# A change to a kernel

A Trainium2 kernel in raw Bass for eight cores. Each change is traced through the code before it is run; then its result is given, and at the end why.

## The inputs

From the reference program:

~~~python
kernel_name = 'mk_prb_d1_jaxref_1024_a08d0b'
def setup_inputs(seed: int = 0):
    np.random.seed(seed)
    _w = jnp.asarray
    def _L0_attn_setup():
        import jax, jax.numpy as jnp
        import numpy as np
        NUM_HEADS = 16
        PAD_ID = 0.0
        key = jax.random.key(seed)
        ks = jax.random.split(key, 9)
        B, T, C = (2, 2048, 1024)
        x = jax.random.normal(ks[0], (B, T, C), dtype=jnp.float32)
        lim = (6.0 / (C + C)) ** 0.5
        def w(k):
            return jax.random.uniform(k, (C, C), dtype=jnp.float32, minval=-lim, maxval=lim)
        def b(k):
            return jax.random.uniform(k, (C,), dtype=jnp.float32)
        return {'x': x, 'wq_w': w(ks[1]), 'wq_b': b(ks[2]), 'wk_w': w(ks[3]), 'wk_b': b(ks[4]), 'wv_w': w(ks[5]), 'wv_b': b(ks[6]), 'wo_w': w(ks[7]), 'wo_b': b(ks[8])}
    _L0_attn_in = _L0_attn_setup()
    def _L0_ffn_setup():
        import jax, jax.numpy as jnp
        import numpy as np
        B, S, D_MODEL, D_HIDDEN = (4, 2048, 1024, 4096)
        def act_quant(x):
            scale = 127.0 / jnp.clip(jnp.max(jnp.abs(x), axis=-1, keepdims=True), 1e-05)
            return jnp.clip(jnp.round(x * scale), -128, 127) / scale
        def weight_quant(w):
            scale = 1.0 / jnp.clip(jnp.mean(jnp.abs(w)), 1e-05)
            return jnp.clip(jnp.round(w * scale), -1, 1) / scale
        def bit_linear(x, w):
            xq = x + jax.lax.stop_gradient(act_quant(x) - x)
            wq = w + jax.lax.stop_gradient(weight_quant(w) - w)
            return jnp.einsum('bsd,hd->bsh', xq, wq)
        def depthwise_conv1d(x_bcl, w, b):
            y = jax.lax.conv_general_dilated(x_bcl, w, window_strides=(1,), padding=[(1, 1)], dimension_numbers=('NCH', 'OIH', 'NCH'), feature_group_count=x_bcl.shape[1])
            return y + b[None, :, None]
        key = jax.random.key(seed)
        ks = jax.random.split(key, 5)
        lim1 = 1.0 / np.sqrt(D_MODEL)
        lim2 = 1.0 / np.sqrt(D_HIDDEN)
        limc = 1.0 / np.sqrt(3.0)
        return {'x': jax.random.normal(ks[0], (B, S, D_MODEL), dtype=jnp.float32), 'w1': jax.random.uniform(ks[1], (D_HIDDEN, D_MODEL), jnp.float32, -lim1, lim1), 'conv_w': jax.random.uniform(ks[2], (D_HIDDEN, 1, 3), jnp.float32, -limc, limc), 'conv_b': jax.random.uniform(ks[3], (D_HIDDEN,), jnp.float32, -limc, limc), 'w2': jax.random.uniform(ks[4], (D_MODEL, D_HIDDEN), jnp.float32, -lim2, lim2)}
    _L0_ffn_in = _L0_ffn_setup()
    _d = {
        "L0_attn_x": _L0_attn_in["x"],
        "L0_attn_wq_w": _L0_attn_in["wq_w"],
        "L0_attn_wq_b": _L0_attn_in["wq_b"],
        "L0_attn_wk_w": _L0_attn_in["wk_w"],
        "L0_attn_wk_b": _L0_attn_in["wk_b"],
        "L0_attn_wv_w": _L0_attn_in["wv_w"],
        "L0_attn_wv_b": _L0_attn_in["wv_b"],
        "L0_attn_wo_w": _L0_attn_in["wo_w"],
        "L0_attn_wo_b": _L0_attn_in["wo_b"],
        "L0_ffn_w1": _L0_ffn_in["w1"],
        "L0_ffn_conv_w": _L0_ffn_in["conv_w"],
        "L0_ffn_conv_b": _L0_ffn_in["conv_b"],
        "L0_ffn_w2": _L0_ffn_in["w2"],
    }
    _x0 = _d["L0_attn_x"]
    _d["L0_attn_x"] = jax.random.normal(jax.random.fold_in(jax.random.key(seed), 1), (8, 2048, 1024), dtype=_x0.dtype)
    del _x0
    return _d
~~~

## The kernel

This version passes the check below. Parts that the changes do not touch are left out, as marked.

~~~python
import numpy as np
import ml_dtypes
from contextlib import ExitStack
import concourse.bass as bass
import concourse.mybir as mybir
from concourse.bass_utils import run_bass_kernel_spmd
from concourse.alu_op_type import AluOpType as OP
F32 = mybir.dt.float32
BF16 = mybir.dt.bfloat16
AF = mybir.ActivationFunctionType
AX = mybir.AxisListType.X
T, C, H, DH, DF = 2048, 1024, 16, 64, 4096
NT = T // 128
NCH = C // 128
NJC = DF // 128
NHP = H // 2
QB = 512
NQB = T // QB
# ... lines 19 to 26 left out
NP = 5
NB1 = 4
def _build():
    nc = bass.Bass("TRN2", target_bir_lowering=False)
    def din(name, shape, dt=F32):
# ... lines 32 to 38 stand in the diff
    bv_d = din("bv", (128, 8)); bob_d = din("bob", (128, C))
    cwe_d = din("cwe", (128, 192)); ones128_d = din("ones128", (128, 128))
    idf_d = din("identf", (128, 128))
    idb_d = din("identb", (128, 128), BF16)
    out_d = nc.dram_tensor("out", [T, C], F32, kind="ExternalOutput").ap()
    w1q_d = nc.dram_tensor("w1q_stage", [NJC, 128, 1024], BF16, kind="Internal").ap()
    w2q_d = nc.dram_tensor("w2q_stage", [DF, C], BF16, kind="Internal").ap()
    res_d = nc.dram_tensor("res_stage", [T, C], F32, kind="Internal").ap()
    st = ExitStack()
    E = st.enter_context
    semn, cnt = {}, {}
    def sem(name):
        if name not in semn:
            semn[name] = E(nc.semaphore(name))
            cnt[name] = 0
        return semn[name]
# ... lines 55 to 57 left out
    def val(name):
        sem(name); return cnt[name]
    identf = E(nc.sbuf_tensor("identf_s", [128, 128], F32))
    identb = E(nc.sbuf_tensor("identb_s", [128, 128], BF16))
    ones128 = E(nc.sbuf_tensor("ones128_s", [128, 128], F32))
# ... lines 63 to 70 left out
    keep = E(nc.sbuf_tensor("keep", [128, 16], F32))
# ... lines 72 to 82 left out
    tiny = E(nc.sbuf_tensor("tiny", [128, 16], F32))
# ... lines 84 to 89 left out
    A = att.enter_context
    xnT = A(nc.sbuf_tensor("xnT", [128, NCH * 2048], BF16))
    xnTv = xnT.ap().rearrange("p (c t) -> p c t", c=NCH)
    wv_sb = A(nc.sbuf_tensor("wv_sb", [128, 2 * 4096], BF16))
    wqk = A(nc.sbuf_tensor("wqk", [128, 4 * 1024], BF16))
# ... lines 95 to 99 left out
    qbuf = A(nc.sbuf_tensor("qbuf", [128, 2 * 1024], BF16))
    kT = A(nc.sbuf_tensor("kroll", [128, 2 * 2048], BF16))
    kTv = kT.ap().rearrange("p (s t) -> p s t", s=2)
    qz = A(nc.sbuf_tensor("qz", [128, 4 * 1024], BF16))
    v_sb = A(nc.sbuf_tensor("v_sb", [128, NT * H * 65], BF16))
    v_v = v_sb.ap().rearrange("p (t h d) -> p t h d", t=NT, h=H)
    probs = A(nc.sbuf_tensor("probs", [128, NP * 1024], BF16))
    cn = A(nc.sbuf_tensor("cn", [128, 2 * 512], BF16))
    cnv = cn.ap().rearrange("p (s q d) -> p s q d", s=2, q=4)
    psV = A(nc.psum_tensor("psV", [128, 1024], F32))
    psQ = A(nc.psum_tensor("psQ", [128, 1024], F32))
    psS = A(nc.psum_tensor("psS", [128, 2048], F32))
# ... lines 112 to 114 left out
    def w_src(ch):
        if ch < W1CH:
            r, h = ch // 4, ch % 4
            return w1_d[r * 128:(r + 1) * 128, h * 1024:(h + 1) * 1024]
        return w2_d[(ch - W1CH) * 128:(ch - W1CH + 1) * 128, :]
    NW = W1CH + W2CH
    NIT = NHP * NQB
    NSTEP = NIT * NT
    jobs = []
# ... lines 124 to 130 stand in the diff
    for n in range(NT):
        strm_items += [("w", ch) for ch in range(5 * n, min(5 * n + 5, NW))]
# ... lines 133 to 141 stand in the diff
    ready_x, ready_m = {}, 0
    acc = 0.0
    for kind, n in strm_items:
        for part in range(parts[kind]):
            pos = acc + weight[kind] * part / parts[kind]
            i = free_steps[int(pos / total_w * len(free_steps))]
            step_strm[i].append((kind, n, part))
            if kind == "x" and part == 3:
                ready_x[n] = i
            if kind == "m" and part == 0:
# ... lines 152 to 194 stand in the diff
    jobs.append(("t", NIT - 1, 0))
    jidx = {j: n for n, j in enumerate(jobs)}
    NJOB = len(jobs)
    J_QKV = max(n for n, j in enumerate(jobs) if j[0] in "kqv") + 1
    J_X = max(n for n, j in enumerate(jobs) if j[0] == "x") + 1
    pv_at = {i: [] for i in range(-1, NSTEP + 1)}
    for g in range(NSTEP):
        late = {0: 2, 1: 1, 2: 1}.get(g % NT, 0)
        pv_at[g + 1 + late].append(g)
# ... lines 204 to 210 stand in the diff
        return strm[:, b * 1024:(b + 1) * 1024]
    def a_sync(q):
        for i in range(NT):
            b = i % 8
            if i >= 8:
# ... lines 216 to 218 left out
        def z_store(ch):
            b = ch % 2
            q.wait_ge(sem("wqv"), ch + 1)
            src = qbuf[:, b * 1024:(b + 1) * 1024]
            if ch < W1CH:
                r, h = ch // 4, ch % 4
# ... lines 225 to 227 left out
            else:
                dst = w2q_d[(ch - W1CH) * 128:(ch - W1CH + 1) * 128, :]
            q.dma_start(out=dst, in_=src).then_inc(sem(f"wqst{b}"), 16)
        for n, (kind, m) in enumerate(loads):
# ... lines 232 to 236 left out
                        in_=src).then_inc(sem(f"sm_l{b}"), 16)
            if n >= 4 and loads[n - 4][0] == "z":
                z_store(loads[n - 4][1])
        for ch in range(NW - 4, NW):
            z_store(ch)
# ... lines 242 to 255 stand in the diff
            g.wait_ge(sem("pq_pe"), jidx[("q", 4 * (hp - 2) + 3, 0)] + 1)
            g.dma_start(out=wqk[:, o + 1024:o + 2048], in_=wk_d[hp]).then_inc(
                sem(f"wk_l{hp % 2}"), 16)
            g.dma_start(out=wqk[:, o:o + 1024], in_=wq_d[hp]).then_inc(
                sem(f"wq_l{hp % 2}"), 16)
    on("gpsimd", a_gload)
    def a_scalar_consts(s):
        s.dma_start(out=identb[:], in_=idb_d[:]).then_inc(sem("cstb"), 16)
# ... lines 264 to 267 left out
        ]:
            s.dma_start(out=dst, in_=src).then_inc(sem("cst"), 16)
    on("scalar", a_scalar_consts)
    CST = 16 * 8
    def a_scalar(s):
# ... lines 273 to 287 left out
        def tile_evac(i):
            for half in range(2):
                n = 2 * i + half
                s.wait_ge(sem("ln_t"), n + 1)
                s.activation(out=xnTv[:, 4 * half:4 * half + 4, i * 128:(i + 1) * 128],
# ... lines 293 to 295 left out
        for i in range(NT):
# ... lines 297 to 299 left out
        tile_evac(NT - 1)
        for i in range(NSTEP):
            s.wait_ge(sem("p_s"), i + 1)
            if i >= NP:
                s.wait_ge(sem("p_pv"), i - NP + 1)
            s.activation(out=probs[:, (i % NP) * 1024:(i % NP + 1) * 1024],
                         in_=psS[:, (i % 2) * 1024:(i % 2 + 1) * 1024],
                         func=AF.Exp, scale=0.125, bias=-B0).then_inc(sem("p_e"), 1)
# ... lines 308 to 314 stand in the diff
            for half in range(2):
                n = 2 * i + half
                if n >= 4:
                    t.wait_ge(sem("ln_e"), n - 3)
                for j in range(4):
                    c = 4 * half + j
                    mm = t.matmul(psS[:, (n % 4) * 512 + j * 128:(n % 4) * 512 + (j + 1) * 128],
                                  qbuf[:, b * 1024 + c * 128:b * 1024 + (c + 1) * 128],
                                  identb[:], start=True, stop=True)
                mm.then_inc(sem("ln_t"), 1)
        def piece(job, p):
            kind, a, b = job
            if p == 0 and jidx[job] >= 2:
                t.wait_ge(sem("pq_ev"), jidx[job] - 1)
            ps = slot(job)
            if kind == "k":
                if p == 0:
                    t.wait_ge(sem(f"wk_l{a % 2}"), 16 * (a // 2 + 1))
                    if a == 0:
                        t.wait_ge(sem("ln_e"), 8 * (b + 1))
                o = (a % 2) * 2048 + 1024 + p * 128
                mm = t.matmul(ps, wqk[:, o:o + 128], xnTv[:, p, b * 512:(b + 1) * 512],
                              start=(p == 0), stop=(p == 7))
            elif kind == "q":
                hp, qb = a // NQB, a % NQB
                if p == 0:
                    t.wait_ge(sem(f"wq_l{hp % 2}"), 16 * (hp // 2 + 1))
                    if hp == 0:
                        t.wait_ge(sem("ln_e"), 8 * (qb + 1))
                o = (hp % 2) * 2048 + p * 128
                mm = t.matmul(ps, wqk[:, o:o + 128], xnTv[:, p, qb * 512:(qb + 1) * 512],
                              start=(p == 0), stop=(p == 7))
            elif kind == "v":
                if p == 0:
# ... lines 349 to 356 stand in the diff
                for j in range(4):
                    mm = t.matmul(ps[:, j * 128:(j + 1) * 128], cnv[:, a % 2, j, :], identb[:],
                                  start=True, stop=True)
            elif kind == "x":
                t.wait_ge(sem("xq_w"), a + 1)
                for j in range(4):
                    o = (a % 2) * 1024 + (4 * b + j) * 128
                    mm = t.matmul(ps[:, j * 128:(j + 1) * 128], qbuf[:, o:o + 128], identb[:],
                                  start=True, stop=True)
            else:
                t.wait_ge(sem("ws_r"), 1)
                mm = t.matmul(ps[:, 0:2], ones128[:], tiny[:, 2:4], start=True, stop=True)
            if p == last_piece[kind]:
                mm.then_inc(sem("pq_pe"), 1)
        def scores(g):
            it, kc = divmod(g, NT)
            hp = it // NQB
            if g == 0:
                t.wait_ge(sem("ln_e"), 2 * NT)
            if g >= 2:
                t.wait_ge(sem("p_e"), g - 1)
            if kc == 0:
                t.wait_ge(sem("pq_ev"), jidx[("q", it, 0)] + 1)
            if it % NQB == 0 and kc % 4 == 0:
                t.wait_ge(sem("pq_ev"), jidx[("k", hp, kc // 4)] + 1)
            for hh in range(2):
                mm = t.matmul(psS[:, (g % 2) * 1024 + hh * 512:(g % 2) * 1024 + (hh + 1) * 512],
                              kTv[:, hp % 2, kc * 128:(kc + 1) * 128],
                              qz[:, (it % 4) * 1024 + hh * 512:(it % 4) * 1024 + (hh + 1) * 512],
                              start=True, stop=True)
            mm.then_inc(sem("p_s"), 1)
        def pv(g):
            it, kc = divmod(g, NT)
# ... lines 390 to 396 stand in the diff
                for qt in range(4):
                    o = (g % NP) * 1024 + hh * 512 + qt * 128
                    mm = t.matmul(psV[:, hh * 512 + qt * 65:hh * 512 + (qt + 1) * 65],
                                  probs[:, o:o + 128], v_v[:, kc, 2 * hp + hh, :],
                                  start=(kc == 0 and qt == 0), stop=(kc == NT - 1),
                                  skip_group_check=True)
            mm.then_inc(sem("p_pv"), 1)
        for i in range(NT):
            tile_transpose(i)
            if i >= 1:
                for job in head_after[i]:
                    for p in range(8):
                        piece(job, p)
        for job in head_after[NT]:
            for p in range(8):
                piece(job, p)
        scores(0)
        for i in range(NSTEP):
            if i + 1 < NSTEP:
                scores(i + 1)
            for job, p in step_pieces[i]:
                piece(job, p)
            for g in pv_at[i]:
# ... lines 420 to 426 stand in the diff
        v.wait_ge(sem("p0v"), 1)
        v.tensor_scalar(tiny[:, 0:1], tiny[:, 4:5], 2.0 ** -30, 1.0,
                        OP.add, OP.subtract).then_inc(sem("p0v"), 1)
        v.wait_ge(sem("p0v"), 2)
        v.tensor_scalar(tiny[:, 1:2], tiny[:, 0:1], 2.0 ** 30, None,
                        OP.mult).then_inc(sem("p0v"), 1)
        v.wait_ge(sem("p0v"), 3)
        v.tensor_scalar(meff[:], tiny[:, 1:2], M64, M32,
                        OP.mult, OP.add).then_inc(sem("p0v"), 1)
        v.wait_ge(sem("p0v"), 4)
        v.tensor_scalar(meffneg[:], meff[:], -1.0, None, OP.mult).then_inc(sem("p0v"), 1)
# ... lines 438 to 442 left out
        def stats(i):
# ... lines 444 to 452 left out
            v.tensor_scalar(keep[:, i:i + 1], xt[:, 0:1], mvar[:, 2 * i:2 * i + 1], 0.0,
                            OP.subtract, OP.not_equal)
        def rsqrt(p):
# ... lines 456 to 464 left out
            dep(v.tensor_tensor(w, r0, r0, OP.mult))
            v.wait_ge(sem("dv"), dv[0])
            dep(v.tensor_tensor(w, w, ve, OP.mult))
            v.wait_ge(sem("dv"), dv[0])
            dep(v.tensor_scalar(w, w, -0.5, 1.5, OP.mult, OP.add))
            v.wait_ge(sem("dv"), dv[0])
            dep(v.tensor_tensor(rstd[:, cols], r0, w, OP.mult))
            v.wait_ge(sem("dv"), dv[0])
            v.tensor_tensor(nmr[:, cols], negm[:, cols], rstd[:, cols],
                            OP.mult).then_inc(sem("ln_s"), 1)
        def evac(job):
            kind, a, b = job
            ps = slot(job)
            v.wait_ge(sem("pq_pe"), jidx[job] + 1)
            if kind == "k":
                if a >= 2:
                    v.wait_ge(sem("p_s"), 64 * (a - 1))
                v.tensor_scalar(kTv[:, a % 2, b * 512:(b + 1) * 512], ps, bkc[:, a:a + 1], None,
                                OP.add).then_inc(sem("pq_ev"), 1)
            elif kind == "q":
                hp, o = a // NQB, (a % 4) * 1024
                if a == 0:
                    v.wait_ge(sem("qz0"), 1)
                if a >= 4:
                    v.wait_ge(sem("p_s"), NT * (a - 3))
                v.tensor_scalar(qz[0:64, o:o + 512], ps[0:64, :], bqc[0:64, hp:hp + 1], None,
                                OP.add)
# ... lines 492 to 502 stand in the diff
                v.tensor_scalar(ctxv[:, hp, qb * 512:(qb + 1) * 512], ps, bvc[:, hp:hp + 1], None,
                                OP.add).then_inc(sem("pq_ev"), 1)
            elif kind == "x":
                v.tensor_copy(xqTv[:, 4 * b:4 * b + 4, a * 128:(a + 1) * 128],
                              ps.rearrange("p (c t) -> p c t", c=4)).then_inc(sem("pq_ev"), 1)
            else:
                v.tensor_scalar(mw[:], ps[:, 0:2], 1.0 / (C * DF), 1e-5,
                                OP.mult, OP.max).then_inc(sem("pq_ev"), 1)
                v.wait_ge(sem("pq_ev"), jidx[job] + 1)
                v.reciprocal(sw[:], mw[:])
                v.tensor_scalar(cws[:], cws[:], mw[:, 0:1], None, OP.mult)
                v.tensor_scalar(cwe[:], cwe[:], mw[:, 0:1], None,
                                OP.mult).then_inc(sem("wmv"), 1)
        def norm(it):
            s2 = it % 2
            v.wait_ge(sem("p_pv"), NT * (it + 1))
            if it >= 2:
                v.wait_ge(sem("pq_pe"), jidx[("t", it - 2, 0)] + 1)
# ... lines 521 to 524 left out
            for hh in range(2):
                acc_v = psV[:, hh * 512:hh * 512 + 260].rearrange("p (q d) -> p q d", q=4)
                v.wait_ge(sem("dv"), dv[0] - 1 + hh)
                v.tensor_tensor(cnv[:, s2, :, hh * 64:(hh + 1) * 64], acc_v[:, :, 0:64],
                                rden[:, 4 * hh:4 * hh + 4].unsqueeze(2).to_broadcast([128, 4, 64]),
                                OP.mult).then_inc(sem("cn_w"), 1)
# ... lines 531 to 533 left out
        def strm_task(kind, n, part):
# ... lines 535 to 538 left out
            elif kind == "x":
                xt = strm_slot((kind, n))
                if part == 0:
                    strm_wait((kind, n))
                    v.tensor_scalar(xt, xt, negm[:, n:n + 1], rstd[:, n:n + 1],
                                    OP.add, OP.mult).then_inc(sem("xq_a"), 1)
# ... lines 545 to 555 left out
                else:
                    v.wait_ge(sem("dv"), dv[0])
                    v.tensor_scalar(xt, xt, tiny[:, 9:10], meff[:, 0:1],
                                    OP.mult, OP.add).then_inc(sem("xq_a"), 1)
                    v.wait_ge(sem("xq_a"), 2 * n + 2)
                    if n < 2:
                        v.wait_ge(sem("ln_t"), 2 * NT)
                    else:
                        v.wait_ge(sem("pq_pe"), jidx[("x", n - 2, 1)] + 1)
                    xqv = v.tensor_scalar(qbuf[:, (n % 2) * 1024:(n % 2 + 1) * 1024], xt,
                                          meffneg[:, 0:1], tiny[:, 7:8], OP.add, OP.mult)
                    xqv.then_inc(sem("xq_w"), 1)
                    v.engine_nop().then_inc(sem("sm_done"), 1)
            elif kind == "m":
                v.wait_ge(sem("sm_done"), lidx[("w", NW - 1)] + 1)
                v.reduce_sum(tiny[:, 2:3], wsum[:, 0:W1CH], axis=AX)
                v.reduce_sum(tiny[:, 3:4], wsum[:, W1CH:NW], axis=AX).then_inc(sem("ws_r"), 1)
            else:
                wt = strm_slot((kind, n))
                if part == 0:
# ... lines 576 to 578 left out
                    v.tensor_scalar(wt, wt, sc, 1.0, OP.mult, OP.min).then_inc(sem("wz"), 1)
# ... lines 580 to 583 left out
                else:
                    v.wait_ge(sem("wz"), 2 * n + 2)
                    if n < 2:
                        v.wait_ge(sem("pq_pe"), J_X)
                    else:
                        v.wait_ge(sem(f"wqst{n % 2}"), 16 * (n // 2))
# ... lines 590 to 600 stand in the diff
        for i in range(NT - 4, NT + 1):
            for job in head_after[i]:
                evac(job)
        for i in range(NSTEP):
            it, s = divmod(i, NT)
            if s == 1 and it >= 1:
                norm(it - 1)
            for kind, n, part in step_strm[i]:
                strm_task(kind, n, part)
            for job in step_jobs[i]:
                evac(job)
        norm(NIT - 1)
        evac(("t", NIT - 1, 0))
    on("vector", a_vector)
    att.close()
    psA = E(nc.psum_tensor("psA", [128, 2048], F32))
    psC = E(nc.psum_tensor("psC", [128, 1536], F32))
    psX = E(nc.psum_tensor("psX", [128, 512], F32))
    NHR = 52
    NHQ = 4
    NB2 = 6
    LAG = 6
    NPAIR = (NTB - 1) * NJC
    NM2 = NPAIR + NJC
# ... lines 625 to 673 left out
    def p5_gload(g):
        g.wait_ge(sem("pq_pe"), J_QKV)
        for cc in range(NCH):
            g.dma_start(out=wo_bf[:, cc * 1024:(cc + 1) * 1024],
                        in_=wo_d[cc * 128:(cc + 1) * 128, :]).then_inc(sem("pj_wo"), 16)
            inc("pj_wo", 16)
    on("gpsimd", p5_gload)
    PJWO = val("pj_wo")
    def p5_gpsimd(g):
        g.wait_ge(sem("pj_bob"), 16)
        for ti in range(NT):
            b = ti % 3
            g.wait_ge(sem(f"pj_xl{b}"), 16 * (ti // 3 + 1))
# ... lines 687 to 689 left out
        for r in range(NM2):
            g.wait_ge(sem("f_chs"), min(r // NJC, NTB - 1) + 1)
            if r >= 2:
                g.wait_ge(sem("f_q"), r - 1)
            g.tensor_tensor(h_unit(r), h_unit(r), shb_unit(r), OP.mult).then_inc(sem("f_qa"), 1)
    on("gpsimd", p5_gpsimd)
    def p5_scalar(s):
        s.wait_ge(sem("wqv"), NW)
        s.wait_ge(sem("wqst0"), WQST)
        s.wait_ge(sem("wqst1"), WQST)
        def center_tap(tb, jc):
            g = tb * NJC + jc
            o = (g % 3) * 512
            ps = mbank(g)
# ... lines 704 to 727 left out
        def abs_one(tb, jc):
            g = tb * NJC + jc
# ... lines 730 to 735 left out
        def scale_rows(tb):
            s.wait_ge(sem("f_chb"), tb + 1)
            if tb >= 1:
                s.wait_ge(sem("f_qa"), tb * NJC)
            s.activation(out=shb_sb[:], in_=psX[:, 0:512],
                         func=AF.Identity).then_inc(sem("f_chs"), 1)
        for tb in range(NTB):
            for jc in range(NJC):
# ... lines 744 to 750 left out
            silu_one(tb, NJC - 2)
            abs_one(tb, NJC - 3)
            silu_one(tb, NJC - 1)
            abs_one(tb, NJC - 2)
            abs_one(tb, NJC - 1)
# ... lines 756 to 763 stand in the diff
                if n >= 4:
                    t.wait_ge(sem("pj_ev"), n - 3)
                for cc in range(NCH):
                    mm = t.matmul(psA[:, (n % 4) * 512:(n % 4) * 512 + 512],
                                  ctxv[:, cc, ti * 128:(ti + 1) * 128],
                                  wo_bf[:, cc * 1024 + co * 512:cc * 1024 + (co + 1) * 512],
                                  start=(cc == 0), stop=(cc == NCH - 1))
                mm.then_inc(sem("pj_o"), 1)
        def mm1(tb, jc):
            g = tb * NJC + jc
            b = g % NB1
            t.wait_ge(sem(f"f_w1l{b}"), 16 * (g // NB1 + 1))
            if g >= 3:
                t.wait_ge(sem("f_cv"), g - 2)
            for cc in range(NCH):
                mm = t.matmul(mbank(g),
                              w1q_sb[:, b * 1024 + cc * 128:b * 1024 + (cc + 1) * 128],
                              xqTv[:, cc, tb * 512:tb * 512 + 512],
                              start=(cc == 0), stop=(cc == NCH - 1))
            if tb == 0:
                if jc >= 1:
                    t.wait_ge(sem("f_e"), jc)
                for cc in range(NCH):
                    halo = xqT[:, cc * 2048 + 511:cc * 2048 + 511 + 1536].rearrange(
                        "p (b w) -> p b w", b=3)[:, :, 0:2]
                    mm = t.matmul(psX[:, jc * 6:jc * 6 + 6],
                                  w1q_sb[:, b * 1024 + cc * 128:b * 1024 + (cc + 1) * 128],
                                  halo, start=(cc == 0), stop=(cc == NCH - 1))
            mm.then_inc(sem("f_m1"), 1)
# ... lines 793 to 798 left out
        def w2_wait(n):
            t.wait_ge(sem(f"f_w2l{n % NB2}"), 16 * (n // NB2 + 1))
        def mm2_pair(r):
# ... lines 802 to 805 left out
            if p in (0, 15):
                for j in range(4):
                    if p == 0 and k >= 1:
                        t.wait_ge(sem("f_fin"), 4 * (k - 1) + j + 1)
                    for m in range(2):
                        mm = mm2_one(k, r, 2 * r + m, j, 2 * p + m, m * 256 + (j // 2) * 128)
                    if p == 15 and j < 3:
                        mm.then_inc(sem("f_bk"), 1)
            else:
                for m in range(2):
                    for j in range(4):
                        mm = mm2_one(k, r, 2 * r + m, j, 2 * p + m, m * 256 + (j // 2) * 128)
            mm.then_inc(sem("f_m2"), 1)
        def chain_max(tb):
# ... lines 820 to 822 left out
            for j in range(4):
                mm = t.transpose(psX[:, j * 128:(j + 1) * 128],
                                 amw[:, j * 128:(j + 1) * 128], identf[:])
            mm.then_inc(sem("f_cht"), 1)
        def chain_rows(tb):
            t.wait_ge(sem("f_chd"), 4 * (tb + 1))
            for j in range(4):
# ... lines 830 to 839 stand in the diff
                r = (tb - 1) * NJC + jc - LAG
                if r == 0:
                    t.wait_ge(sem("pj_ev"), 2 * NT)
                if r >= 0:
                    mm2_pair(r)
# ... lines 845 to 855 left out
        t.wait_ge(sem("f_cv"), NTB * NJC)
        k6, k7 = 2 * NTB - 2, 2 * NTB - 1
        for jc in range(NJC - 4):
# ... lines 859 to 866 left out
            for j in range(4):
                mm = mm2_one(k7, r, n, j, jc, 256 + (j // 2) * 128)
            mm.then_inc(sem("f_m2"), 1)
        for jc in range(NJC - 4, NJC):
            t.wait_ge(sem("f_q"), NPAIR + jc + 1)
            w2_wait(2 * NPAIR + jc)
        for k, col in ((k6, 0), (k7, 256)):
            for j in range(4):
                for jc in range(NJC - 4, NJC):
                    mm = mm2_one(k, NPAIR + jc, 2 * NPAIR + jc, j, jc, col + (j // 2) * 128)
                mm.then_inc(sem("f_bk"), 1)
    on("tensor", p5_tensor)
    def p5_vector(v):
        v.wait_ge(sem("wmv"), 1)
        def evac(ti):
            b = ti % 3
            for co in range(2):
                n = ti * 2 + co
                v.wait_ge(sem("pj_o"), n + 1)
                v.wait_ge(sem("pj_xb"), ti + 1)
                dst = xb[:, b * 1024 + co * 512:b * 1024 + (co + 1) * 512]
                v.tensor_tensor(dst, psA[:, (n % 4) * 512:(n % 4) * 512 + 512], dst,
                                OP.add).then_inc(sem("pj_ev"), 1)
        def conv(tb, jc):
            g = tb * NJC + jc
            ub = g % 3
            ps = mbank(g)
            ua = u_sb[:, ub * 512:(ub + 1) * 512]
            if tb == 0:
                v.wait_ge(sem("f_m1"), g + 1)
                v.tensor_tensor(edge[:, jc * 6:jc * 6 + 6], psX[:, jc * 6:jc * 6 + 6],
                                cwe[:, jc * 6:jc * 6 + 6], OP.mult).then_inc(sem("f_e"), 1)
            v.wait_ge(sem("f_c1"), g + 1)
            v.scalar_tensor_tensor(ua[:, 1:512], ps[:, 0:511], cws[:, jc * 3:jc * 3 + 1],
                                   ua[:, 1:512], OP.mult, OP.add).then_inc(sem("f_o2"), 1)
# ... lines 902 to 928 left out
        def chain(tb):
# ... lines 930 to 936 left out
            v.tensor_scalar(shc[:, tb * 4:tb * 4 + 4], mx4[:], 1.0 / 127.0, mw[:, 1:2],
                            OP.mult, OP.mult).then_inc(sem("f_v"), 1)
            v.wait_ge(sem("f_v"), 4 * tb + 4)
            for j in range(4):
                v.tensor_scalar(dg[:, j * 128:(j + 1) * 128], identf[:], rc4[:, j:j + 1],
                                127.0, OP.mult, OP.mult).then_inc(sem("f_chd"), 1)
# ... lines 943 to 948 left out
        def finals(k):
            tb, half = k // 2, k % 2
            for j in range(4):
# ... lines 952 to 957 left out
                b = (k % 2) * 2 + j // 2
                if j % 2 == 0:
                    v.wait_ge(sem(f"f_xl{b}"), 16 * (k // 2 + 1))
                ti = tb * 4 + half * 2 + j // 2
                osl = xo[:, b * 1024 + (j % 2) * 512:b * 1024 + (j % 2) * 512 + 512]
# ... lines 963 to 973 stand in the diff
        for tb in range(1, NTB):
            for jc in range(NJC):
                if jc == 21:
                    finals(2 * tb - 2)
                if jc == 5 and tb >= 2:
                    finals(2 * tb - 3)
                r = (tb - 1) * NJC + jc - LAG + 1
# ... lines 981 to 995 left out
        for jc in range(NJC):
# ... lines 997 to 1000 left out
    def p5_sync(q):
        def x_load(ti):
            b = ti % 3
            if ti >= 3:
                q.wait_ge(sem(f"pj_st{b}"), 16 * (ti // 3))
            q.dma_start(out=xb[:, b * 1024:(b + 1) * 1024],
                        in_=x_d[ti * 128:(ti + 1) * 128, :]).then_inc(sem(f"pj_xl{b}"), 16)
        def res_store(ti):
            b = ti % 3
            q.wait_ge(sem("pj_ev"), 2 * ti + 2)
            q.dma_start(out=res_d[ti * 128:(ti + 1) * 128, :],
                        in_=xb[:, b * 1024:(b + 1) * 1024]).then_inc(sem(f"pj_st{b}"), 16)
            inc(f"pj_st{b}", 16)
        def w1_load(g):
            b = g % NB1
            if g >= NB1:
                q.wait_ge(sem("f_m1"), g - NB1 + 1)
            q.dma_start(out=w1q_sb[:, b * 1024:(b + 1) * 1024],
                        in_=w1q_d[g % NJC]).then_inc(sem(f"f_w1l{b}"), 16)
        def w2_load(n):
            jc = w2_unit(n)
            if n >= NB2:
                q.wait_ge(sem("f_m2"), w2_step(n - NB2) + 1)
            q.dma_start(out=w2q_sb[:, (n % NB2) * 1024:(n % NB2 + 1) * 1024],
                        in_=w2q_d[jc * 128:(jc + 1) * 128, :]).then_inc(
                            sem(f"f_w2l{n % NB2}"), 16)
        def xr_load(k):
            for m in range(2):
                b = (k % 2) * 2 + m
                if k >= 2:
                    q.wait_ge(sem(f"f_st{b}"), 16 * (k // 2))
                ti = 2 * k + m
                q.dma_start(out=xo[:, b * 1024:(b + 1) * 1024],
                            in_=res_d[ti * 128:(ti + 1) * 128, :]).then_inc(sem(f"f_xl{b}"), 16)
        def out_store(k):
            for m in range(2):
                b = (k % 2) * 2 + m
                ti = 2 * k + m
                q.wait_ge(sem("f_fin"), 4 * k + 2 * m + 2)
                q.dma_start(out=out_d[ti * 128:(ti + 1) * 128, :],
                            in_=xo[:, b * 1024:(b + 1) * 1024]).then_inc(sem(f"f_st{b}"), 16)
                inc(f"f_st{b}", 16)
        q.wait_ge(sem("pq_pe"), J_QKV)
        q.dma_start(out=bob, in_=bob_d[:]).then_inc(sem("pj_bob"), 16)
        for ti in range(3):
            x_load(ti)
        q.wait_ge(sem("wqv"), NW)
        q.wait_ge(sem("wqst0"), WQST)
# ... lines 1049 to 1070 stand in the diff
                w2_load(2 * r + NB2 + 1)
                k = r // 16
                if k >= 1 and r % 16 == 3:
                    out_store(k - 1)
                if k >= 1 and r % 16 == 10 and k + 1 < 2 * NTB - 2:
                    xr_load(k + 1)
        for n in range(2 * (NPAIR - LAG) + NB2, NW2):
            w2_load(n)
            if n == 2 * NPAIR + 8:
                out_store(2 * NTB - 3)
                xr_load(2 * NTB - 2)
                xr_load(2 * NTB - 1)
        out_store(2 * NTB - 2)
        out_store(2 * NTB - 1)
        for b in range(4):
            q.wait_ge(sem(f"f_st{b}"), val(f"f_st{b}"))
# ... lines 1087 to 1090 left out
def kernel(L0_attn_x, L0_attn_wq_w, L0_attn_wq_b, L0_attn_wk_w, L0_attn_wk_b,
           L0_attn_wv_w, L0_attn_wv_b, L0_attn_wo_w, L0_attn_wo_b,
           L0_ffn_w1, L0_ffn_conv_w, L0_ffn_conv_b, L0_ffn_w2):
    f32 = lambda a: np.ascontiguousarray(np.asarray(a, dtype=np.float32))
    x = f32(L0_attn_x)
    def colswizzle(w, nb, bw):
        wt = np.asarray(w, dtype=np.float32).T
        return np.ascontiguousarray(
# ... lines 1099 to 1105 stand in the diff
    cw = f32(np.asarray(L0_ffn_conv_w).reshape(32, 128, 3).transpose(1, 0, 2).reshape(128, 96))
    cb = f32(np.asarray(L0_ffn_conv_b).reshape(32, 128).T)
    bq = f32(np.asarray(L0_attn_wq_b).reshape(8, 128).T)
    bk = f32(np.asarray(L0_attn_wk_b).reshape(8, 128).T)
    bv = f32(np.asarray(L0_attn_wv_b).reshape(8, 128).T)
    bob = f32(np.broadcast_to(np.asarray(L0_attn_wo_b).reshape(1, C), (128, C)))
# ... lines 1112 to 1114 left out
    identb = np.eye(128, dtype=ml_dtypes.bfloat16)
    if _NC_CACHE[0] is None:
        _NC_CACHE[0] = _build()
    nc = _NC_CACHE[0]
    shared = dict(wq_t=wq_t, wk_t=wk_t, wv_t=wv_t, wo_t=wo_t, w1_t=w1_t,
                  w2_t=w2_t, cw=cw, cb=cb, bq=bq, bk=bk, bv=bv, bob=bob, cwe=cwe, ones128=ones128,
                  identf=identf, identb=identb)
# ... lines 1122 to 1126 left out
~~~

## The check

Each version is built for the chip and then run in the instruction-level simulator with its race detector on. The run must end, and the outputs must be finite and agree with the reference within bounds. A version can fail by a data race, a semaphore race, a deadlock, NaN or inf, wrong values, a read of memory that it has not written, or a refusal by the build. The simulator fills memory that was never written with NaN and refuses most reads of bytes that still belong to an earlier tile.

## Change 1, to the kernel above

~~~diff
--- before.py
+++ after.py
@@ -32,7 +32,7 @@
         return nc.dram_tensor(name, list(shape), dt, kind="ExternalInput").ap()
     x_d = din("x", (T, C))
     wq_d = din("wq_t", (8, 128, 1024)); wk_d = din("wk_t", (8, 128, 1024))
-    wv_d = din("wv_t", (2, 128, 4096)); wo_d = din("wo_t", (C, C))
+    wv_d = din("wv_t", (4, 128, 2048)); wo_d = din("wo_t", (C, C))
     w1_d = din("w1_t", (C, DF)); w2_d = din("w2_t", (DF, C))
     cw_d = din("cw", (128, 96)); cb_d = din("cb", (128, 32))
     bq_d = din("bq", (128, 8)); bk_d = din("bk", (128, 8))
@@ -124,7 +124,9 @@
     head_after = {i: [] for i in range(NT + 1)}
     for i in range(1, NT + 1):
         if i % 4 == 0:
-            head_after[i] += [("k", 0, i // 4 - 1), ("q", i // 4 - 1, 0)]
+            head_after[i].append(("k", 0, i // 4 - 1))
+        if i in (4, 8):
+            head_after[i].append(("q", i // 4 - 1, 0))
         head_after[i].append(("v", i - 1, 0))
         jobs += head_after[i]
     strm_items = []
@@ -133,9 +135,9 @@
         if 5 * n < NW <= 5 * n + 5:
             strm_items.append(("m", 0))
         strm_items.append(("x", n))
-    strm_items += [("z", ch) for ch in range(NW)]
-    weight = {"w": 2.5, "x": 4.6, "m": 1.0, "z": 3.7}
-    parts = {"w": 1, "x": 4, "m": 1, "z": 3}
+    strm_items += [("gap", 0)] + [("z", ch) for ch in range(NW)]
+    weight = {"w": 2.5, "x": 4.6, "m": 1.0, "gap": 8.0, "z": 3.7}
+    parts = {"w": 1, "x": 4, "m": 1, "gap": 0, "z": 3}
     total_w = sum(weight[k] for k, _ in strm_items)
     free_steps = [i for i in range(3, NSTEP - 24) if i % NT not in (0, 1)]
     step_strm = {i: [] for i in range(NSTEP)}
@@ -152,43 +154,58 @@
                 ready_m = i
         acc += weight[kind]
     step_pieces = {i: [] for i in range(NSTEP)}
-    cap = [1.0, 2.4, 2.4, 0.3, 0.3] + [1.3] * 11
-    pend_x = sorted((i, n) for n, i in ready_x.items())
-    m_done = False
+    n_pieces = {"k": 8, "q": 8, "v": 8, "t": 1, "x": 1, "m": 1}
+    piece_cost = {"k": 1.0, "q": 1.0, "v": 0.55, "t": 0.3, "x": 0.3, "m": 0.5}
+    evac_steps = {"k": 2, "q": 3, "v": 2, "t": 2, "x": 2, "m": 2}
+    cap_full = [1.2, 2.4, 2.4, 0.6, 0.6] + [1.8] * 11
+    cap_less = [1.0, 2.0, 2.0, 0.4, 0.4] + [1.2] * 11
+    due = {}
     for it in range(NIT):
-        hp = it // NQB
-        big = []
+        hp, s0 = it // NQB, it * NT
+        big = [("v", (2 * it + m) % NT, 1 + (2 * it + m) // NT) for m in range(2)
+               if 2 * it + m < 3 * NT]
         if hp < NHP - 1:
-            big.append(("k", hp + 1, it % NQB))
-        if 2 <= it < NIT - 2:
+            big.insert(0, ("k", hp + 1, it % NQB))
+        if it < NIT - 2:
             big.append(("q", it + 2, 0))
-        if it < NT:
-            big.append(("v", it, 1))
-        n_p = 8 * len(big)
-        done, s, t_due = 0, 0, it >= 1
-        cum = 0.0
-        for s in range(NT):
-            step = it * NT + s
-            cum += cap[s]
-            target = int(round(n_p * cum / sum(cap)))
-            while True:
-                if done % 8 == 0:
-                    if t_due and s >= 6:
-                        step_pieces[step].append((("t", it - 1, 0), 0))
-                        t_due = False
-                    if not m_done and ready_m < step - 1 and s >= 2:
-                        step_pieces[step].append((("m", 0, 0), 0))
-                        m_done = True
-                    while pend_x and pend_x[0][0] < step - 1 and s >= 2:
-                        n = pend_x.pop(0)[1]
-                        step_pieces[step] += [(("x", n, 0), 0), (("x", n, 1), 0)]
-                if done >= target:
+        for m, job in enumerate(big):
+            due[job] = s0 + (0, 4, 8, 10)[m]
+        if it >= 1:
+            due[("t", it - 1, 0)] = s0 + 5
+    for n, step in ready_x.items():
+        due[("x", n, 0)] = due[("x", n, 1)] = step + 2
+    due[("m", 0, 0)] = ready_m + 2
+    wait_list = sorted(due, key=lambda jb: due[jb])
+    ends = [-9, -9]
+    kinds = ["v", "v"]
+    cur, nxt = None, 0
+    credit = 0.0
+    for step in range(NSTEP):
+        cap = cap_full if step < 25 * NT else cap_less
+        credit = min(credit + cap[step % NT], 4.0)
+        while credit > 0.3:
+            if cur is None:
+                ready = [jb for jb in wait_list if due[jb] <= step]
+                if not ready or step < ends[-2] + evac_steps[kinds[-2]]:
                     break
-                step_pieces[step].append((big[done // 8], done % 8))
-                done += 1
-        assert done == n_p and not t_due
-    assert m_done and not pend_x
-    last_piece = {"k": 7, "q": 7, "v": 7, "t": 0, "x": 0, "m": 0}
+                small = [jb for jb in ready if jb[0] in "txm"]
+                cur, nxt = (small or ready)[0], 0
+                wait_list.remove(cur)
+            step_pieces[step].append((cur, nxt))
+            credit -= piece_cost[cur[0]]
+            nxt += 1
+            if nxt == n_pieces[cur[0]]:
+                ends.append(step)
+                kinds.append(cur[0])
+                cur = None
+    assert cur is None and not wait_list, (cur, wait_list)
+    first_z = min(i for i in range(NSTEP) for e in step_strm[i] if e[0] == "z")
+    done_at = {jb: step for step in range(NSTEP) for jb, p in step_pieces[step]}
+    assert done_at[("m", 0, 0)] < first_z and done_at[("x", NT - 1, 1)] < first_z
+    assert all(done_at[("q", it, 0)] < it * NT - 2 for it in range(2, NIT))
+    assert all(done_at[("k", hp, b)] < hp * 64 + 4 * b - 2 for hp in range(1, NHP) for b in range(4))
+    assert all(done_at[("v", ti, q)] < q * 128 + ti - 1 for q in range(1, 4) for ti in range(NT))
+    last_piece = {k: n - 1 for k, n in n_pieces.items()}
     step_jobs = {i: [j for j, p in step_pieces[i] if p == last_piece[j[0]]] for i in range(NSTEP)}
     for i in range(NSTEP):
         jobs += step_jobs[i]
@@ -204,7 +221,7 @@
     def slot(j):
         n = jidx[j] % 2
         return psQ[:, n * 512:(n + 1) * 512]
-    loads = [e for e in strm_items if e[0] != "m"]
+    loads = [e for e in strm_items if e[0] in "wxz"]
     lidx = {e: n for n, e in enumerate(loads)}
     def strm_slot(e):
         b = lidx[e] % 4
@@ -242,14 +259,16 @@
     on("sync", a_sync)
     WQST = 16 * (NW // 2)
     def a_gload(g):
-        g.memset(qz[:], 0.0).then_inc(sem("qz0"), 1)
+        g.dma_start(out=wv_sb[:, 0:2048], in_=wv_d[0]).then_inc(sem("wv_l0"), 16)
         g.dma_start(out=wqk[:, 1024:2048], in_=wk_d[0]).then_inc(sem("wk_l0"), 16)
         g.dma_start(out=wqk[:, 0:1024], in_=wq_d[0]).then_inc(sem("wq_l0"), 16)
-        g.dma_start(out=wv_sb[:, 0:4096], in_=wv_d[0]).then_inc(sem("wv_l0"), 16)
+        g.memset(qz[:], 0.0).then_inc(sem("qz0"), 1)
         g.wait_ge(sem("ln_x"), NT - 2)
         g.dma_start(out=wqk[:, 3072:4096], in_=wk_d[1]).then_inc(sem("wk_l1"), 16)
         g.dma_start(out=wqk[:, 2048:3072], in_=wq_d[1]).then_inc(sem("wq_l1"), 16)
-        g.dma_start(out=wv_sb[:, 4096:8192], in_=wv_d[1]).then_inc(sem("wv_l1"), 16)
+        for n in range(1, 4):
+            g.dma_start(out=wv_sb[:, n * 2048:(n + 1) * 2048], in_=wv_d[n]).then_inc(
+                sem(f"wv_l{n}"), 16)
         for hp in range(2, NHP):
             o = (hp % 2) * 2048
             g.wait_ge(sem("pq_pe"), jidx[("k", hp - 2, 3)] + 1)
@@ -308,7 +327,6 @@
     on("scalar", a_scalar)
     def a_tensor(t):
         t.wait_ge(sem("cstb"), 16)
-        t.wait_ge(sem("cst"), CST)
         def tile_transpose(i):
             t.wait_ge(sem("ln_x"), i + 1)
             b = i % 2
@@ -349,8 +367,8 @@
                     t.wait_ge(sem(f"wv_l{b}"), 16)
                     if b == 0:
                         t.wait_ge(sem("ln_e"), 2 * (a + 1))
-                mm = t.matmul(ps, xnTv[:, p, a * 128:(a + 1) * 128],
-                              wv_sb[:, b * 4096 + p * 512:b * 4096 + (p + 1) * 512],
+                mm = t.matmul(ps[:, 0:256], xnTv[:, p, a * 128:(a + 1) * 128],
+                              wv_sb[:, b * 2048 + p * 256:b * 2048 + (p + 1) * 256],
                               start=(p == 0), stop=(p == 7))
             elif kind == "t":
                 t.wait_ge(sem("cn_w"), 2 * (a + 1))
@@ -390,7 +408,7 @@
             hp = it // NQB
             t.wait_ge(sem("p_e"), g + 1)
             if it % NQB == 0:
-                t.wait_ge(sem("pq_ev"), jidx[("v", kc, hp // 4)] + 1)
+                t.wait_ge(sem("pq_ev"), jidx[("v", kc, hp // 2)] + 1)
             for hh in range(2):
                 if kc == 0 and it >= 1:
                     t.wait_ge(sem("cn_w"), 2 * (it - 1) + hh + 1)
@@ -420,7 +438,6 @@
                 pv(g)
         for g in pv_at[NSTEP]:
             pv(g)
-        piece(("t", NIT - 1, 0), 0)
     on("tensor", a_tensor)
     def a_vector(v):
         v.memset(tiny[:, 4:5], 1.0).then_inc(sem("p0v"), 1)
@@ -492,11 +509,11 @@
                 v.tensor_scalar(qz[64:128, o + 512:o + 1024], ps[64:128, :],
                                 bqc[64:128, hp:hp + 1], None, OP.add).then_inc(sem("pq_ev"), 1)
             elif kind == "v":
-                v.tensor_scalar(v_v[:, a, 8 * b:8 * b + 8, 0:64],
-                                ps.rearrange("p (h d) -> p h d", h=8), keep[:, a:a + 1], None,
-                                OP.mult)
-                v.tensor_copy(v_v[:, a, 8 * b:8 * b + 8, 64:65],
-                              keep[:, a:a + 1].unsqueeze(1).to_broadcast([128, 8, 1])
+                v.tensor_scalar(v_v[:, a, 4 * b:4 * b + 4, 0:64],
+                                ps[:, 0:256].rearrange("p (h d) -> p h d", h=4),
+                                keep[:, a:a + 1], None, OP.mult)
+                v.tensor_copy(v_v[:, a, 4 * b:4 * b + 4, 64:65],
+                              keep[:, a:a + 1].unsqueeze(1).to_broadcast([128, 4, 1])
                               ).then_inc(sem("pq_ev"), 1)
             elif kind == "t":
                 hp, qb = a // NQB, a % NQB
@@ -590,11 +607,12 @@
                     v.tensor_scalar(qbuf[:, (n % 2) * 1024:(n % 2 + 1) * 1024], wt,
                                     meffneg[:, 0:1], None, OP.add).then_inc(sem("wqv"), 1)
                     v.engine_nop().then_inc(sem("sm_done"), 1)
-        v.wait_ge(sem("cst"), CST)
         for i in range(NT):
             stats(i)
             if i % 4 == 3:
                 rsqrt(i // 4)
+            if i == 5:
+                v.wait_ge(sem("cst"), CST)
             if i >= 5:
                 for job in head_after[i - 4]:
                     evac(job)
@@ -756,8 +774,6 @@
         scale_rows(NTB - 1)
     on("scalar", p5_scalar)
     def p5_tensor(t):
-        t.wait_ge(sem("pq_ev"), NJOB)
-        t.wait_ge(sem("pj_wo"), PJWO)
         def proj(ti):
             for co in range(2):
                 n = ti * 2 + co
@@ -830,10 +846,23 @@
                 mm = t.matmul(psX[:, j * 128:(j + 1) * 128], ones128[:],
                               dg[:, j * 128:(j + 1) * 128], start=True, stop=True)
             mm.then_inc(sem("f_chb"), 1)
+        t.wait_ge(sem("p_e"), NSTEP)
+        mm1(0, 0)
+        mm1(0, 1)
+        j_t = ("t", NIT - 1, 0)
+        t.wait_ge(sem("pq_ev"), jidx[j_t] - 1)
+        t.wait_ge(sem("cn_w"), 2 * NIT)
+        for j in range(4):
+            mm = t.matmul(slot(j_t)[:, j * 128:(j + 1) * 128], cnv[:, (NIT - 1) % 2, j, :],
+                          identb[:], start=True, stop=True)
+        mm.then_inc(sem("pq_pe"), 1)
+        t.wait_ge(sem("pq_ev"), NJOB)
+        t.wait_ge(sem("pj_wo"), PJWO)
         for ti in range(NT):
             proj(ti)
-            mm1(0, 2 * ti)
-            mm1(0, 2 * ti + 1)
+            for jc in (2 * ti + 2, 2 * ti + 3):
+                if jc < NJC:
+                    mm1(0, jc)
         for tb in range(1, NTB):
             for jc in range(NJC):
                 mm1(tb, jc)
@@ -963,11 +992,11 @@
                 v.scalar_tensor_tensor(osl, gbank(k, j), shc[:, ti:ti + 1], osl,
                                        OP.mult, OP.add).then_inc(sem("f_fin"), 1)
         for ti in range(NT):
-            evac(ti)
             for jc in (2 * ti, 2 * ti + 1):
                 conv(0, jc)
                 if jc >= 5 and jc % 2 == 1:
                     amax(0, (jc - 5) // 2)
+            evac(ti)
         amax(0, 14)
         amax(0, 15)
         amax_fold(0)
@@ -1049,22 +1078,27 @@
         q.wait_ge(sem("wqst1"), WQST)
         for g in range(NB1):
             w1_load(g)
+        w1_load(NB1)
+        w1_load(NB1 + 1)
         for ti in range(NT):
             res_store(ti)
-            for g in (2 * ti + NB1, 2 * ti + 1 + NB1):
-                w1_load(g)
+            for g in (2 * ti + NB1 + 2, 2 * ti + 3 + NB1):
+                if g < NJC + NB1:
+                    w1_load(g)
             if ti >= 1 and ti + 2 < NT:
                 x_load(ti + 2)
         q.wait_ge(sem("pj_o"), 2 * NT)
-        for n in range(NB2):
-            w2_load(n)
-        for b in range(3):
-            q.wait_ge(sem(f"pj_st{b}"), val(f"pj_st{b}"))
-        xr_load(0)
-        xr_load(1)
         for i in range(NJC, NTB * NJC):
             if i + NB1 < NTB * NJC:
                 w1_load(i + NB1)
+            if NJC <= i < NJC + 3:
+                w2_load(2 * (i - NJC))
+                w2_load(2 * (i - NJC) + 1)
+            if i == NJC + 4:
+                for b in range(3):
+                    q.wait_ge(sem(f"pj_st{b}"), val(f"pj_st{b}"))
+                xr_load(0)
+                xr_load(1)
             r = i - NJC - LAG
             if r >= 0:
                 w2_load(2 * r + NB2)
@@ -1099,7 +1133,7 @@
             wt.reshape(8, 128, nb, bw).transpose(2, 1, 0, 3).reshape(nb, 128, 8 * bw))
     wq_t = colswizzle(L0_attn_wq_w, 8, 128)
     wk_t = colswizzle(L0_attn_wk_w, 8, 128)
-    wv_t = colswizzle(L0_attn_wv_w, 2, 512)
+    wv_t = colswizzle(L0_attn_wv_w, 4, 256)
     wo_t = f32(np.asarray(L0_attn_wo_w).T)
     w1_t = f32(np.asarray(L0_ffn_w1).T)
     w2_t = f32(np.asarray(L0_ffn_w2).T)
~~~

### Trace

1. Hunks in order.
- `wv_d` becomes (4,128,2048).
- Head q jobs stay only at i=4 and 8.
- `strm_items` gains a `gap` entry with 0 parts.
- A new greedy scheduler fills `step_pieces`, and `loads` filters on "wxz".
- `a_gload` loads four wv chunks on `wv_l0..3`, and the `qz` memset moves behind three DMAs.
- The tensor `cst` wait is removed. The v matmul is now 256 wide in psQ, and pv waits on group `hp // 2`.
- The last t piece leaves `a_tensor`, the v evacuation covers 4 heads, and the vector `cst` wait moves to i==5.
- `p5_tensor` opens with `p_e`, mm1(0,0), mm1(0,1), the last t, then the `NJOB` and `PJWO` waits. The proj/mm1 loop shifts by two.
- `p5_vector` puts convs before `evac(ti)`. `p5_sync` reorders w1, w2 and xr loads. The host swizzle becomes (4, 256).

2. V weights. `colswizzle(..., 4, 256)` gives (4,128,2048). Chunk b sits at `wv_sb` columns b*2048 to b*2048+2047, and b=3 ends at 8192, the buffer's width. Piece p reads b*2048+p*256, so p=7, b=3 ends at 8192. The evacuation writes heads 4b..4b+3, and pv for pair hp reads heads 2hp and 2hp+1, which are in group hp//2 (hp=7: heads 14 and 15, group 3). The jobs cover (2it+m) < 48, hence b=1..3 with 16 tiles each. Each b waits on its own `wv_l{b}` at 16. Consistent.

3. Q jobs. The head gives q0 and q1; `it < NIT - 2` gives q2..q31. For q4, slot 0 of `qz`, the evacuation waits `p_s >= 16*(4-3)`, so the scores of iteration 0 are finished. q2 is due at step 0, after `scores(0)` has waited `ln_e >= 32`. The reload of wqk for hp=2 waits for k(0,3) and q3 on `pq_pe`; q3 is due in iteration 1 and k(2,0) in iteration 4. No cycle there.

4. Does interleaving break `jidx`? The scheduler holds one `cur` until its last piece, so jobs complete in issue order, and `jobs += step_jobs[i]` lists them in that order. A job's first piece waits for the evacuation two jobs back, which the vector performs at the same step or earlier. The x pairs share a due step and the sort is stable, so (n,0) precedes (n,1). Both precede the first z by the assert on (x, NT-1, 1).

5. Could norm(it-1) starve? It waits for t(it-2), due at step 16(it-1)+5 and chosen ahead of large jobs. pv(16it), which waits for norm(it-1), is placed at step 16it+3. About thirteen steps lie between, while the gate on `ends[-2]` is at most three steps plus the running job. It holds.

6. Removed `cst` wait on tensor. The transposes in `a_tensor` use `identb`, covered by `cstb`. `ones128` is first read in the m piece, behind `ws_r`, which the vector raises after its own `cst` wait at i==5. Vector bias reads are in evac, whose first call is also after that wait. Whether `stats` or `rsqrt` for i<5 reads a DMA constant is partly in left-out lines; the printed lines read `xt`, `mvar`, `negm` and work columns.

7. `gap` has `parts` 0, so its inner loop does nothing; it only adds 8.0 to `acc`. It is absent from `loads`, so `lidx` is unchanged.

8. Start of `p5_tensor`, which follows `a_tensor` on the same queue. After `t.wait_ge(sem("p_e"), NSTEP)` comes mm1(0,0), g=0. It waits `f_w1l0 >= 16`. The sync queue issues that load after `pq_pe >= J_QKV`, `wqv >= NW` and the wqst waits; the last t is none of these, so it arrives. With jc=0 there is no `f_e` wait. The halo matmul goes into psX and `f_m1` becomes 1. Its reads of `xqTv` are ordered: t(NIT-2) already required `pq_ev` past every x job.

9. mm1(0,1): g=1, tb=0, jc=1. Main matmuls run after `f_w1l1 >= 16`. Then:
`if jc >= 1: t.wait_ge(sem("f_e"), jc)` asks for `f_e >= 1`.
Who raises `f_e`? In `conv(tb, jc)` for tb==0: `v.tensor_tensor(edge[...], psX[...], ...).then_inc(sem("f_e"), 1)`. So conv(0,0) on the vector queue must run first.

10. Can the vector engine reach conv(0,0)? `a_vector` ends with `norm(NIT - 1)` and then `evac(("t", NIT - 1, 0))`, both untouched. norm(31) waits `p_pv >= 512`, and all pv were issued before mm1, so it passes and raises `cn_w` to 64. It also needs t(29), done. The evacuation then executes `v.wait_ge(sem("pq_pe"), jidx[job] + 1)`. The job is appended last by `jobs.append(("t", NIT - 1, 0))`, so the value is NJOB.

11. Who brings `pq_pe` to NJOB? The other NJOB-1 jobs each raise it once. The last increment used to come from `piece(("t", NIT - 1, 0), 0)` in `a_tensor`, which the diff removes. Its replacement is the loop of four matmuls with `mm.then_inc(sem("pq_pe"), 1)` in `p5_tensor`, placed after `mm1(0, 1)`. Tensor matmuls keep program order, and the queue cannot pass a semaphore wait.

12. The cycle: tensor stands in mm1(0,1) at `f_e >= 1` with `f_e` = 0. Vector stands in evac of t(31) at `pq_pe >= NJOB` with NJOB-1. `f_e` needs conv(0,0), behind that evac; `pq_pe` needs the t matmuls, behind mm1(0,1). VectorE is a strict FIFO per the Trainium skill's PSUM page, so conv cannot overtake. Could the first mm1 alone feed it? It raises `f_m1` to 1, but conv(0,0) is still queued behind the evac. No schedule escapes.

13. Remaining places. The early psC/psX writes follow `p_e >= NSTEP`, so psS is read out; the definition of `mbank` is left out. Scalar `center_tap` can now start before norm(31) finishes, and whether `u_sb` overlaps attention buffers is in left-out lines. In `p5_sync`, w1_load(4) and (5) wait `f_m1` 1 and 2; the second also stalls, since mm1(0,1) never completes. In the proj loop, ti=15 would give jc 32 and 33, both skipped. w2 loads 0..5 come at i=32..34, and w2_load(6) at r=0 (i=38), in order.

14. Weighing. The reshaped V path, the scheduler and the constant waits close. The stall between `f_e` and `pq_pe` is certain on every schedule, and each wait and its only printed increment are visible. Any overlap of `u_sb` is only possible. The forecast is that the run stops with tensor and vector waiting on each other at the attention/FFN seam.

Verdict before the run: it deadlocks (chance of passing: 3 in 100).

### Result

The version deadlocked.

~~~text
DeadlockException: Deadlock detected!
simulate(): machine quiescent with 5 timeline(s) still parked — deadlock:
  Core 0: PE waits for DVE, DVE waits for PE.
  Core 0: PE is stuck at I-14105 (EventSemaphore, just before kernel.py:805): f_e (Sem164) is 0 and must be >= 1. DVE I-17385 (TensorTensor, kernel.py:926) would add 1, but comes 5 instructions after I-12377, where DVE is stuck; 31 more instructions would add to it.
  Core 0: DVE is stuck at I-12377 (EventSemaphore, just before kernel.py:520): pq_pe (Sem126) is 192 and must be >= 193. PE I-14119 (Matmult, kernel.py:856) would add 1, but comes 14 instructions after I-14105, where PE is stuck.
  Core 0: PL is stuck at I-12399 (EventSemaphore, just before kernel.py:705): pj_xl0 (Sem148) is 16 and must be >= 32. SP I-18890 (DMACopy, kernel.py:1035) would add 16, but comes 15 instructions after I-18875, where SP is stuck; 4 more instructions would add to it.
  Core 0: SP is stuck at I-18875 (EventSemaphore, just before kernel.py:1047): f_m1 (Sem155) is 1 and must be >= 2. PE I-14113 (Matmult, kernel.py:805) would add 1, but comes 8 instructions after I-14105, where PE is stuck; 126 more instructions would add to it.
  Core 0: ACT is stuck at I-12814 (EventSemaphore, just before kernel.py:735): f_m1 (Sem155) is 1 and must be >= 2. PE I-14113 (Matmult, kernel.py:805) would add 1, but comes 8 instructions after I-14105, where PE is stuck; 126 more instructions would add to it.
~~~

## Trying a fix

Step 12 found it: PE holds f_e at 0 in `mm1(0, 1)`, and DVE holds pq_pe at 192 of 193 behind it. The last t matmuls must be issued before `mm1(0, 1)`; `mm1(0, 0)` has no `f_e` wait and may stay early.

~~~diff
--- before.py
+++ after.py
@@ -849,5 +849,4 @@
         t.wait_ge(sem("p_e"), NSTEP)
         mm1(0, 0)
-        mm1(0, 1)
         j_t = ("t", NIT - 1, 0)
         t.wait_ge(sem("pq_ev"), jidx[j_t] - 1)
@@ -857,4 +856,5 @@
                           identb[:], start=True, stop=True)
         mm.then_inc(sem("pq_pe"), 1)
+        mm1(0, 1)
         t.wait_ge(sem("pq_ev"), NJOB)
         t.wait_ge(sem("pj_wo"), PJWO)
~~~

The t matmuls need only `cn_w` 64 and an earlier `pq_ev`, so `pq_pe` reaches 193, the evacuation ends and `conv(0, 0)` raises `f_e`. `mm1(0, 1)` then supplies `conv(0, 1)` before `evac(0)`. Later loads and projections keep their order. What remains is a race or wait in left-out lines of the FFN part, which the stall hid; the early `center_tap(0, 0)` is the likeliest place. The printed orders close, so passing is likely. Chance of passing: 86 in 100.

The patched version passed the check.

The run confirms the cure in the simulator; the patched version was not run on a chip. The patch gives up only the overlap of `mm1(0, 1)` with the wait for the last `cn_w`; below the `NJOB` wait the call would also work, with more order. "The t matmuls need only `cn_w` 64 and an earlier `pq_ev`" leaves out `mm1(0, 0)` and its `f_w1l0` wait, ahead on the same queue.

## Why change 1 failed

The deciding rule, that a wait must not precede on its own queue the work that its increment depends on, follows from the code's order. The Trainium skill's page on hangs lists unsatisfiable waits among the causes. In the earlier kernel `piece(("t", NIT - 1, 0), 0)` closed `a_tensor`, ahead of every `mm1`, and so protected these lines. A chip would hang too (not run).

The trace in hindsight. The forecast was right, and steps 9 to 12 decided it. Step 3 is false in "q2 is due at step 0": at it 0 `big` holds k, v, v, q, so q2 is due at step 10; the ordering it argued for still holds. Step 5 is false in saying that norm(it-1) waits for t(it-2): `norm(it)` waits for `jidx[("t", it - 2, 0)]`, so norm(it-1) waits for t(it-3), due at 16(it-2)+5, 16 steps earlier than the step said; the conclusion holds with more room. Step 7 is false in "it only adds 8.0 to `acc`": the entry also adds 8.0 to `total_w`, by which every position is divided; the verdict does not rest on it. Steps 6 and 13 rested partly on left-out lines (early constants, `mbank`, `u_sb`). The possible `u_sb` overlap stands unchanged in the patched version, which still starts `mm1(0, 0)` early; the race detector reported nothing there, which settles the doubts for the simulator only.

To carry over. When work of a later phase is hoisted above the last job of an earlier phase, check every wait inside each hoisted call, index by index, for an increment that another engine issues only after waiting, directly or through further waits, on that last job.
